# A change to a kernel

A Trainium2 kernel in Tile for eight cores. Each change is traced through the code before it is run; then its result is given, and at the end why.

## The inputs

From the reference program:

~~~python
kernel_name = 'mk_adj_preln_d4_adj_r2_3ce88e'
~~~

The reference program's inputs, by name, type and shape, before any split over the cores:

~~~text
x: bfloat16 [32, 256, 128]
adj: bfloat16 [256, 256]
L0_gnn_q: bfloat16 [128, 128]
L0_gnn_k: bfloat16 [128, 128]
L0_gnn_v: bfloat16 [128, 128]
L1_gnn_weight_1: bfloat16 [128, 128, 7]
L2_gnn_others_weight: bfloat16 [128, 128]
L2_gnn_self_weight: bfloat16 [128, 128]
L2_gnn_att_weight: bfloat16 [256, 1]
L3_gnn_W: bfloat16 [2, 128, 128]
L3_gnn_e: bfloat16 [1, 128]
L3_gnn_bias: bfloat16 [128]
~~~

## The kernel

This version passes the check below.

~~~python
from concourse import bass, mybir
F32 = mybir.dt.float32
BF = mybir.dt.bfloat16
ACTF = mybir.ActivationFunctionType
ALU = mybir.AluOpType
AX = mybir.AxisListType
ENG = mybir.EngineType
NEG = -9000000000000000.0
NB = 4
BIAS = {"V": 0.3, "G": 0.0}
KEEP_WARM = 0.7
EPS = 1e-5
LNEXP = "natural_log_exp_and_others"
EXPTANH = "exp_and_others"
def input_shard_spec():
    return {"x": (("core_a", "core_b", "hbm"), None, None)}
class Strand:
    def __init__(self, gen, prio, t):
        self.gen, self.prio, self.last = gen, prio, t
        self.ready, self.eng = t, None
        self.req = None
class Order:
    def __init__(self, banks, loads, filler):
        self.filler = filler
        self.bank_at = {b: 0.0 for b in banks}
        self.done = dict(loads)
        self.free = {}
        self.columns, self.rates = {}, {}
        self.strands = []
    def tensor_time(self, cost, t):
        k = int((t + 3.55) / 3.413)
        if k not in self.rates:
            full = self.columns.get(k - 1, 0) >= 3060
            self.rates[k] = (2.0 if self.rates.get(k - 1, 1.2) > 1.2 else 2.4) if full else 1.2
        self.columns[k] = self.columns.get(k, 0) + 2000 * cost
        return 2.0 * cost / self.rates[k]
    def add(self, gen, prio, t=0.0):
        s = Strand(gen, prio, t)
        self.strands.append(s)
        self.step(s, None)
    def step(self, s, value):
        while True:
            try:
                s.req = s.gen.send(value)
            except StopIteration:
                self.strands.remove(s)
                return
            value = None
            if s.req[0] == "free":
                for b in s.req[1]:
                    self.bank_at[b] = s.last
            elif s.req[0] == "freeat":
                self.add(self.free_after(*s.req[1:]), 0, s.last)
            elif s.req[0] == "wait":
                s.req = ("op", (("none", 0.0),), s.req[1], None, True)
                return
            elif s.req[0] == "spawn":
                self.add(s.req[1], s.req[2], s.last)
            else:
                return
    def free_after(self, banks, deps):
        yield ("op", (("none", 0.0),), deps, None, True)
        yield ("free", banks)
    def start(self, s):
        r = s.req
        if r[0] == "banks":
            if len(self.bank_at) < r[1]:
                return None
            return max(s.last, sorted(self.bank_at.values())[r[1] - 1])
        _, ways, deps, name, chained = r
        t = (s.ready if ways[0][0] == s.eng == "P" else s.last) if chained else 0.0
        for d in deps:
            if d not in self.done:
                return None
            t = max(t, self.done[d])
        s.way = min(ways, key=lambda w: max(t, self.free.get(w[0], 0.0)) + w[1] + BIAS.get(w[0], 0.0))
        return max(t, self.free.get(s.way[0], 0.0))
    def run(self):
        while self.strands:
            best = None
            for s in self.strands:
                t = self.start(s)
                if t is not None and (best is None or (t, s.prio) < best[:2]):
                    best = (t, s.prio, s)
            assert best is not None, [s.req for s in self.strands]
            t, _, s = best
            if s.req[0] == "banks":
                got = sorted(self.bank_at, key=self.bank_at.get)[:s.req[1]]
                for b in got:
                    del self.bank_at[b]
                s.last = max(s.last, t)
                self.step(s, got)
                continue
            _, _, deps, name, chained = s.req
            eng, cost = s.way
            if eng == "none":
                s.last = t
                self.step(s, eng)
                continue
            if eng == "P":
                at = self.free.get("P", 0.5)
                until = at + (t - at) * KEEP_WARM - 0.1
                idle = [b for b, freed in self.bank_at.items() if freed <= at]
                while idle and at < until:
                    self.filler(idle[0])
                    at += self.tensor_time(0.128, at)
                cost = self.tensor_time(cost, max(t, at))
            if not (eng == s.eng == "P"):
                s.ready = s.last
            s.eng = eng
            self.free[eng] = t + cost
            end = t + cost + (0.2 if eng == "P" else 0.14)
            s.last = max(s.last, end)
            if name is not None:
                self.done[name] = end
            self.step(s, eng)
def op(eng, cost, deps=(), name=None, chained=True):
    return ("op", ((eng, cost),), deps, name, chained)
def alt(ways, deps=(), name=None, chained=True):
    return ("op", ways, deps, name, chained)
def kernel(tc, ins, outs):
    nc = tc.nc
    V, S, G, T = nc.vector, nc.scalar, nc.gpsimd, nc.tensor
    with (
        tc.tile_pool(name="const", bufs=1) as cp,
        tc.tile_pool(name="psum", bufs=1, space=bass.MemoryType.PSUM) as pp,
    ):
        def cst(shape, dt, name):
            return cp.tile(shape, dt, name=name)
        own = [pp.tile([128, 512], F32, name=f"own{b}") for b in range(NB)]
        banks = [pp.tile([128, 512], F32, name=f"bank{i}") for i in range(4)]
        def flipped(b):
            return own[b][:, 0:128].bitcast(BF)
        x0 = cst([128, NB, 2, 128], BF, "x0")
        adj = cst([128, 2, 256], BF, "adj")
        qk = cst([128, 2, 128], BF, "qk")
        vw = cst([128, 128], BF, "vw")
        w1r = cst([128, 128, 7], BF, "w1r")
        wos = cst([128, 2, 128], BF, "wos")
        att = cst([128, 2], BF, "att")
        w3 = cst([128, 2, 128], BF, "w3")
        ecol = cst([128, 1], BF, "ecol")
        elast = cst([128, 1], BF, "elast")
        bias2 = cst([1, 2, 128], BF, "bias2")
        for u in range(2):
            nc.sync.dma_start(out=x0[:, 2 * u:2 * u + 2],
                              in_=ins["x"][2 * u:2 * u + 2].rearrange("b (p t) c -> p b t c", t=2))
        nc.scalar.dma_start(out=qk[:, 0], in_=ins["L0_gnn_q"][:, :])
        nc.scalar.dma_start(out=qk[:, 1], in_=ins["L0_gnn_k"][:, :])
        nc.sync.dma_start(out=adj[:], in_=ins["adj"].rearrange("(p t) j -> p t j", t=2))
        nc.scalar.dma_start(out=vw[:], in_=ins["L0_gnn_v"][:, :])
        nc.sync.dma_start(out=w1r[:], in_=ins["L1_gnn_weight_1"][:, :, :])
        nc.sync.dma_start(out=wos[:, 0], in_=ins["L2_gnn_others_weight"][:, :])
        nc.sync.dma_start(out=wos[:, 1], in_=ins["L2_gnn_self_weight"][:, :])
        nc.sync.dma_start(out=att[:], in_=ins["L2_gnn_att_weight"].rearrange("(t f) o -> f (t o)", t=2))
        nc.sync.dma_start(out=w3[:], in_=ins["L3_gnn_W"].rearrange("g c o -> c g o"))
        nc.sync.dma_start(out=ecol[:], in_=ins["L3_gnn_e"].rearrange("o r -> r o"))
        nc.sync.dma_start(out=elast[:], in_=ins["L3_gnn_e"][0:1, 127:128].broadcast_to([128, 1]))
        for t in range(2):
            nc.sync.dma_start(out=bias2[:, t], in_=ins["L3_gnn_bias"].rearrange("(o c) -> o c", o=1))
        loads = dict(x0=2.5, x1=3.5, qk=3.6, adj=4.2, vw=4.2, w1r=5.2, wos=5.6, att=6.2, w3=6.5, ecol=7.0)
        warm = cst([128, 256], BF, "warm")
        identf = cst([128, 128], F32, "identf")
        ident = cst([128, 128], BF, "ident")
        epst = cst([128, 1], F32, "epst")
        mhalf = cst([128, 2], F32, "mhalf")
        onesb = cst([128, 128], BF, "onesb")
        AT = cst([128, 2, 256], BF, "AT")
        A2T = cst([128, 2, 256], BF, "A2T")
        A3T = cst([128, 2, 256], BF, "A3T")
        adjv = adj[:].rearrange("p t (j s) -> p t s j", s=2)
        mqk = cst([128, 128], BF, "mqk")
        vx = cst([128, 129], BF, "vx")
        wc = cst([128, 4, 129], BF, "wc")
        wx = cst([128, 2, 129], BF, "wx")
        wu = cst([128, 2, 2], BF, "wu")
        mk = cst([128, 512], BF, "mk")
        halves = cst([128, 2], BF, "halves")
        cx = cst([128, 129], BF, "cx")
        perm = cst([128, 2, 128], F32, "perm")
        mb = cst([128, 2, 2, 64], F32, "mb")
        m2 = cst([128, 2, 2, 64], BF, "m2")
        ntb = cst([128, 2], F32, "ntb")
        cnt = cst([128, 2], F32, "cnt")
        A4T = cst([128, 2, 256], BF, "A4T")
        dg = cst([128, 2, 128], BF, "dg")
        hv = [cst([128, 2, 130], BF, f"hv{b}") for b in range(NB)]
        xc = [cst([128, 2, 130], BF, f"xc{b}") for b in range(NB)]
        mv = [cst([128, 2, 2], F32, f"mv{b}") for b in range(NB)]
        every = [cst([128, 8, 256], BF, f"every{b}") for b in range(NB)]
        yo = [cst([128, 2, 128], BF, f"yo{b}") for b in range(NB)]
        x4 = [[cst([128, 2, 130], BF, f"x{l}_{b}") for b in range(NB)] for l in range(4)]
        def flat(t):
            return t.rearrange("p a b -> p (a b)")
        def wide(s, n):
            return s.unsqueeze(2).broadcast_to([128, 2, n])
        def copy(e, out, in_):
            (S.copy if e == "A" else V.tensor_copy)(out, in_)
        def scale(e, out, in_, by):
            if e == "A":
                S.activation(out, in_, ACTF.Copy, scale=by)
            else:
                (V if e == "V" else G).tensor_scalar(out, in_, by, None, op0=ALU.mult)
        def tt(e, out, a, b, f):
            (V if e == "V" else G).tensor_tensor(out, a, b, op=f)
        def ts(e, *args, **kw):
            (V if e == "V" else G).tensor_scalar(*args, **kw)
        def psum_copy(n, deps=(), name=None, chained=True):
            return alt((("A", 0.051 + n / 1200), ("V", 0.065 + n / 960)), deps, name, chained)
        def first():
            yield op("V", 0.1)
            V.memset(warm[:], 0.0)
            yield op("V", 0.01)
            V.memset(epst[:], EPS)
            yield op("V", 0.01)
            V.memset(mhalf[:], -0.5)
            yield op("V", 0.15, name="ones")
            V.memset(onesb[:], 1.0)
            yield op("G", 0.5)
            G.memset(identf[:], 1.0)
            yield op("G", 0.24)
            G.affine_select(out=identf[:], in_=identf[:], pattern=[[-1, 128]], compare_op=ALU.is_equal,
                            fill=0.0, base=0, channel_multiplier=1)
            yield op("G", 0.23, name="ident")
            G.tensor_copy(ident[:], identf[:])
            yield op("V", 0.01)
            V.memset(halves[:], 0.0)
            yield op("V", 0.01)
            V.memset(halves[0:64, 0:1], 1.0)
            yield op("V", 0.01, name="halves")
            V.memset(halves[64:128, 1:2], 1.0)
            for b in range(NB):
                yield op("G", 0.03, name=("hvone", b))
                G.memset(hv[b][:, :, 129:130], 1.0)
        def setup_qk():
            yield op("A", 1.3, name="tab0")
            S.preload_act_table_set(EXPTANH)
            (k,) = yield ("banks", 1)
            p = banks[k][:].bitcast(BF)
            yield op("P", 0.06, ("qk", "ident"))
            T.transpose(p[:, 0:128], qk[:, 0], ident[:])
            yield op("P", 0.06)
            T.transpose(p[:, 128:256], qk[:, 1], ident[:])
            qkT = cst([128, 2, 128], BF, "qkT")
            e = yield psum_copy(256)
            copy(e, flat(qkT[:]), p[:, :256])
            m = banks[k][:, 256:384]
            yield op("P", 0.06)
            T.matmul(m, lhsT=qkT[:, 0], rhs=qkT[:, 1], start=True, stop=True)
            e = yield psum_copy(128, name="mqk")
            copy(e, mqk[:], m)
            yield ("free", [k])
        def transpose4(dst, blocks, deps, name):
            (k,) = yield ("banks", 1)
            p = banks[k][:].bitcast(BF)
            for tj in range(2):
                for ti in range(2):
                    yield op("P", 0.06, deps)
                    T.transpose(p[:, (tj * 2 + ti) * 128:(tj * 2 + ti + 1) * 128], blocks[:, ti, tj], ident[:])
            e = yield psum_copy(512, name=name)
            copy(e, flat(dst[:]), p[:, 0:512])
            yield ("free", [k])
        def centering():
            yield op("V", 0.2, ("ident",))
            V.tensor_scalar(cx[:, 0:128], identf[:], 1.0 / 128, None, op0=ALU.subtract)
            yield op("V", 0.06, name="cx")
            V.memset(cx[:, 128:129], 1.0 / 128)
        def bf_copy(n, deps=(), name=None):
            return alt((("A", 0.051 + n / 1200), ("V", 0.065 + n / 1920)), deps, name)
        def setup_v():
            (k,) = yield ("banks", 1)
            p = banks[k][:].bitcast(BF)
            yield op("P", 0.06, ("vw", "ident"))
            T.transpose(p[:, 0:128], vw[:], ident[:])
            vT = cst([128, 128], BF, "vT")
            e = yield bf_copy(128)
            copy(e, vT[:], p[:, 0:128])
            m = banks[k][:, 256:385]
            yield op("P", 0.06, ("cx",))
            T.matmul(m, lhsT=vT[:], rhs=cx[:], start=True, stop=True)
            e = yield psum_copy(129, name="vx")
            copy(e, vx[:], m)
            yield ("free", [k])
        def setup_powers():
            for dst, src, need, name in ((A2T, AT, ("AT",), "A2T"), (A3T, A2T, (), "A3T")):
                (k,) = yield ("banks", 1)
                m = banks[k][:]
                for tj in range(2):
                    for tk in range(2):
                        yield op("P", 0.12, need)
                        T.matmul(m[:, tj * 256:(tj + 1) * 256], lhsT=adjv[:, tk, tj], rhs=src[:, tk],
                                 start=(tk == 0), stop=(tk == 1))
                e = yield psum_copy(512, name=name)
                copy(e, flat(dst[:]), m)
                yield ("free", [k])
        def setup_w1():
            (k,) = yield ("banks", 1)
            p = banks[k][:].bitcast(BF)
            w1v = w1r[:].rearrange("c o k -> c k o")
            for n in range(7):
                yield op("P", 0.06, ("w1r", "ident"))
                T.transpose(p[:, n * 128:(n + 1) * 128], w1v[:, n], ident[:])
            w1T = cst([128, 7, 128], BF, "w1T")
            e = yield bf_copy(896)
            copy(e, flat(w1T[:]), p[:, 0:896])
            yield ("free", [k])
            for half in range(2):
                (k,) = yield ("banks", 1)
                m = banks[k][:, 0:258]
                for n in range(2):
                    w = (1 + 2 * half + n) % 4
                    parts = (w, w + 3) if w else (0,)
                    for part in parts:
                        yield op("P", 0.06, ("cx",))
                        T.matmul(m[:, n * 129:(n + 1) * 129], lhsT=w1T[:, part], rhs=cx[:],
                                 start=(part == parts[0]), stop=(part == parts[-1]))
                e = yield psum_copy(258, name="wc")
                copy(e, flat(wc[:, 2 * half:2 * half + 2]), m)
                yield ("free", [k])
        def setup_w2():
            (k,) = yield ("banks", 1)
            p = banks[k][:].bitcast(BF)
            for n in range(2):
                yield op("P", 0.06, ("wos", "ident"))
                T.transpose(p[:, n * 128:(n + 1) * 128], wos[:, n], ident[:])
            woT = cst([128, 2, 128], BF, "woT")
            e = yield bf_copy(256)
            copy(e, flat(woT[:]), p[:, 0:256])
            m = banks[k][:, 256:258]
            yield op("P", 0.03, ("att",))
            T.matmul(m, lhsT=woT[:, 0], rhs=att[:], start=True, stop=True)
            def columns():
                (j,) = yield ("banks", 1)
                mm = banks[j][:, 0:258]
                for n in range(2):
                    yield op("P", 0.06, ("cx",))
                    T.matmul(mm[:, n * 129:(n + 1) * 129], lhsT=woT[:, n], rhs=cx[:], start=True, stop=True)
                e = yield psum_copy(258, name="wx")
                copy(e, flat(wx[:]), mm)
                yield ("free", [j])
            yield ("spawn", columns(), 4.5)
            ua = cst([128, 2], F32, "ua")
            yield op("V", 0.07)
            V.tensor_copy(ua[:], m)
            yield ("free", [k])
            yield op("V", 0.07)
            V.tensor_copy(wu[:, :, 1], ua[:])
            yield op("V", 0.07, name="wu")
            V.tensor_tensor(wu[:, :, 0], ua[:, 0:1].broadcast_to([128, 2]), ua[:, 1:2].broadcast_to([128, 2]), op=ALU.add)
        def setup_perm():
            yield op("G", 0.24)
            G.memset(perm[:], 0.0)
            for base in (0, -128):
                yield op("G", 0.35, name="perm")
                G.affine_select(out=perm[:], in_=perm[:], pattern=[[1, 2], [2, 128]], compare_op=ALU.not_equal,
                                fill=1.0, base=base, channel_multiplier=-1)
        def setup_masks():
            ATv = AT[:].rearrange("p k (t i) -> p k t i", t=2)
            yield op("G", 0.82, ("AT",), "mb")
            G.tensor_scalar(mb[:], ATv[:, :, :, 0:64], 0.0, NEG, op0=ALU.is_le, op1=ALU.mult)
            (k,) = yield ("banks", 1)
            mkv = mk[:].rearrange("p (t j s) -> p t s j", t=2, s=2)
            num = banks[k][:, 0:4].rearrange("p (k h) -> p k h", k=2)
            for tk in range(2):
                for t in range(2):
                    yield op("P", 0.02, ("mk", "halves"))
                    T.matmul(num[:, tk], lhsT=mkv[:, t, tk], rhs=halves[:], start=(t == 0), stop=(t == 1))
            nu = cst([128, 2, 2], F32, "nu")
            yield op("V", 0.07)
            V.tensor_copy(nu[:], num)
            yield ("free", [k])
            allz = cst([128, 2], F32, "allz")
            yield op("V", 0.07)
            V.tensor_scalar(ntb[:], nu[:, :, 1], 0.0, -NEG, op0=ALU.is_le, op1=ALU.mult)
            yield op("V", 0.07, chained=False)
            V.tensor_tensor(allz[:], nu[:, :, 0], nu[:, :, 1], op=ALU.add)
            yield op("V", 0.07)
            V.tensor_scalar(allz[:], allz[:], 0.0, None, op0=ALU.is_le)
            yield op("V", 0.07, name="masks")
            V.scalar_tensor_tensor(cnt[:], allz[:], 128.0, nu[:, :, 1], op0=ALU.mult, op1=ALU.add)
            for k in range(2):
                yield op("G", 0.6, name="m2", chained=(k == 0))
                G.tensor_scalar(m2[:, k], ATv[:, k, :, 64:128], 0.0, allz[:, k:k + 1], op0=ALU.is_gt, op1=ALU.max)
        def setup_l3():
            tri = cst([128, 128], F32, "tri")
            yield op("G", 0.14)
            G.memset(tri[:], 1.0)
            yield op("G", 0.24)
            G.affine_select(out=tri[:], in_=tri[:], pattern=[[1, 128]], compare_op=ALU.is_gt,
                            fill=0.0, base=0, channel_multiplier=-1)
            iof = cst([128, 128], F32, "iof")
            yield op("G", 0.18)
            G.iota(iof[:], pattern=[[1, 128]], base=0, channel_multiplier=0, allow_small_or_imprecise_dtypes=True)
            iop = cst([128, 1], F32, "iop")
            yield op("G", 0.08)
            G.iota(iop[:], pattern=[[0, 1]], base=-255, channel_multiplier=1, allow_small_or_imprecise_dtypes=True)
            onesr = cst([128, 512], BF, "onesr")
            yield op("G", 0.46)
            G.memset(onesr[:], 1.0)
            yield op("V", 0.2, ("adj",), "mk")
            V.tensor_scalar(mk[:], flat(adj[:]), 0.0, None, op0=ALU.is_gt)
            mbn = cst([128, 512], F32, "mbn")
            def side():
                e = yield alt((("G", 1.88), ("V", 0.4)), name="mbn")
                ts(e, mbn[:], mk[:], 1.0, -NEG, op0=ALU.subtract, op1=ALU.mult)
            yield ("spawn", side(), 50)
            cum = cst([128, 512], F32, "cum")
            yield op("V", 1.12)
            V.tensor_tensor_scan(cum[:], onesr[:], mk[:], 0.0, op0=ALU.mult, op1=ALU.add)
            (k,) = yield ("banks", 1)
            off = banks[k][:, 0:1]
            yield op("P", 0.06)
            T.matmul(off, lhsT=tri[:], rhs=cum[:, 511:512], start=True, stop=True)
            offs = cst([128, 3], F32, "offs")
            yield op("V", 0.07)
            V.tensor_copy(offs[:, 0:1], off)
            yield ("free", [k])
            yield op("V", 0.07)
            V.tensor_tensor(offs[:, 1:2], offs[:, 0:1], cum[:, 511:512], op=ALU.add)
            yield op("V", 0.07, name="offs")
            V.tensor_scalar(offs[:, 2:3], offs[:, 0:1], -256.0, None, op0=ALU.add)
            oh = cst([128, 128], BF, "oh")
            oh2 = cst([128, 128], BF, "oh2")
            def side2():
                e = yield alt((("G", 0.57), ("V", 0.26)))
                ts(e, oh[:], iof[:], offs[:, 0:1], None, op0=ALU.is_ge)
                e = yield alt((("G", 0.57), ("V", 0.26)))
                ts(e, oh2[:], iof[:], offs[:, 1:2], None, op0=ALU.is_lt)
                e = yield alt((("G", 0.38), ("V", 0.14)), name="oh")
                tt(e, oh[:], oh[:], oh2[:], ALU.mult)
            yield ("spawn", side2(), 45)
            rk = cst([128, 512], BF, "rk")
            yield op("V", 0.4)
            V.tensor_scalar(rk[:], cum[:], offs[:, 2:3], 0.0, op0=ALU.add, op1=ALU.min)
            e = yield alt((("V", 0.34), ("G", 1.1)))
            tt(e, rk[:], rk[:], mk[:], ALU.mult)
            aw = cst([128, 512], F32, "aw")
            def side3():
                e = yield alt((("G", 1.9), ("V", 0.4)), ("ecol",))
                ts(e, aw[:], rk[:], -128.0, elast[:], op0=ALU.is_ge, op1=ALU.mult)
                e = yield alt((("G", 1.22), ("V", 0.6)), ("mbn",), "aw")
                tt(e, aw[:], aw[:], mbn[:], ALU.add)
            yield ("spawn", side3(), 46)
            em = cst([128, 1], F32, "em")
            yield op("V", 0.13)
            V.tensor_scalar(em[:], iop[:], -128.0, ecol[:], op0=ALU.is_lt, op1=ALU.mult)
            yield ("wait", ("oh",))
            (k,) = yield ("banks", 1)
            p = banks[k][:].bitcast(BF)
            yield op("P", 0.06)
            T.transpose(p[:, :128], oh[:], ident[:])
            ohT = cst([128, 128], BF, "ohT")
            yield op("V", 0.19)
            V.tensor_scalar(ohT[:], p[:, :128], em[:], None, op0=ALU.mult)
            yield ("free", [k])
            (k,) = yield ("banks", 1)
            gg = banks[k][:]
            yield op("P", 0.25, ("oh",))
            T.matmul(gg, lhsT=oh[:], rhs=rk[:], start=True, stop=True)
            sel = cst([128, 512], BF, "sel")
            yield op("V", 0.66)
            V.tensor_scalar(sel[:], gg, iop[:], None, op0=ALU.is_equal)
            yield ("free", [k])
            (k,) = yield ("banks", 1)
            vv = banks[k][:]
            yield op("P", 0.25)
            T.matmul(vv, lhsT=ohT[:], rhs=sel[:], start=True, stop=True)
            av = cst([128, 512], F32, "av")
            rm = cst([128, 2], F32, "rm")
            for t in range(2):
                yield op("V", 0.35, ("aw",))
                V.tensor_tensor_reduce(av[:, t * 256:(t + 1) * 256], vv[:, t * 256:(t + 1) * 256],
                                       aw[:, t * 256:(t + 1) * 256], scale=1.0, scalar=-3.0e38,
                                       op0=ALU.add, op1=ALU.max, accum_out=rm[:, t:t + 1])
            yield ("free", [k])
            yield op("V", 0.07)
            V.tensor_scalar(rm[:], rm[:], -1.0, None, op0=ALU.mult)
            rz = cst([128, 2], F32, "rz")
            ae = cst([128, 514], BF, "ae")
            for t in range(2):
                yield op("A", 0.5, chained=(t == 0))
                S.activation(ae[:, t * 256:(t + 1) * 256], av[:, t * 256:(t + 1) * 256], ACTF.Exp,
                             bias=rm[:, t:t + 1], accum_out=rz[:, t:t + 1])
            yield op("V", 0.08)
            V.reciprocal(rz[:], rz[:])
            for t in range(2):
                e = yield alt((("V", 0.2), ("A", 0.4)), chained=(t == 0))
                scale(e, ae[:, t * 256:(t + 1) * 256], ae[:, t * 256:(t + 1) * 256], rz[:, t:t + 1])
            diag = ae[:].rearrange("p (t x) -> p t x", t=2)[:, :, 0:256].rearrange("p t (j s) -> p t j s", s=2)[:, :, :, 0]
            e = yield alt((("V", 0.34), ("G", 0.62)), name="dg")
            tt(e, dg[:], diag, ident[:].unsqueeze(1).broadcast_to([128, 2, 128]), ALU.mult)
            e = yield alt((("V", 0.34), ("G", 0.62)))
            tt(e, diag, diag, dg[:], ALU.subtract)
            yield from transpose4(A4T, ae[:, 0:512].rearrange("p (t j s) -> p t s j", t=2, s=2), (), "A4T")
        def relu(e, out, in_):
            if e == "A":
                S.activation(out, in_, ACTF.Relu)
            else:
                V.tensor_scalar(out, in_, 0.0, None, op0=ALU.max)
        sc0 = 1.0 / (8.0 * 128.0 ** 0.5)
        tanhs = tuple(("tanh", b) for b in range(NB))
        def tables():
            yield op("A", 1.3, tanhs, "tab2")
            S.preload_act_table_set(LNEXP)
        rstd = {(l, b): cst([128, 2], F32, f"rs{l}_{b}") for l in range(1, 4) for b in range(NB)}
        rs_0 = {}
        def stats(b):
            sb_ = cst([128, 2, 6], F32, f"sb{b}")
            for t in range(2):
                yield op("V", 0.2, (f"x{b // 2}",), chained=(t == 0))
                V.bn_stats(sb_[:, t], x0[:, b, t])
            for t in range(2):
                yield op("V", 0.08, name=("mv", b), chained=(t == 0))
                V.bn_aggr(mv[b][:, t], sb_[:, t])
            yield ("spawn", residual0(b), b + 20)
            ve = cst([128, 2], F32, f"ve{b}")
            yield op("V", 0.07)
            V.tensor_scalar(ve[:], mv[b][:, :, 1], EPS, None, op0=ALU.add)
            rs_0[b] = cst([128, 2], F32, f"rs0_{b}")
            yield op("G", 0.67)
            G.tensor_tensor(rs_0[b][:], ve[:], mhalf[:], op=ALU.pow)
            yield ("spawn", layer0(b), b - 8)
        def residual0(b):
            yield op("G", 0.13)
            G.tensor_copy(xc[b][:, :, 128], mv[b][:, :, 0])
            for t in range(2):
                e = yield alt((("G", 0.57), ("V", 0.17)), name=("xc", b), chained=(t == 0))
                ts(e, xc[b][:, t, 0:128], x0[:, b, t], mv[b][:, t, 0:1], None, op0=ALU.subtract)
        def layer0(b):
            rs = rs_0[b]
            z = cst([128, 2, 128], BF, f"z{b}")
            hp = flipped(b)
            for t in range(2):
                yield op("V", 0.22, chained=(t == 0))
                V.tensor_scalar(z[:, t], x0[:, b, t], mv[b][:, t, 0:1], rs[:, t:t + 1],
                                op0=ALU.subtract, op1=ALU.mult)
            for t in range(2):
                yield op("P", 0.06, ("ident",))
                T.transpose(hp[:, t * 128:(t + 1) * 128], z[:, t], ident[:])
            hT = cst([128, 2, 128], BF, f"hT0_{b}")
            e = yield alt((("A", 0.26), ("V", 0.2)))
            relu(e, flat(hT[:]), hp)
            gp = own[b][:, 256:512]
            yield op("P", 0.12, ("mqk",))
            T.matmul(gp, lhsT=mqk[:], rhs=flat(hT[:]), start=True, stop=True)
            def values():
                (k,) = yield ("banks", 1)
                hvv = banks[k][:, 0:258].rearrange("p (t c) -> p t c", t=2)
                for t in range(2):
                    yield op("P", 0.06, ("vx",))
                    T.matmul(hvv[:, t], lhsT=hT[:, t], rhs=vx[:], start=True, stop=True)
                e = yield psum_copy(258, (("hvone", b),), ("hv", b))
                copy(e, hv[b][:, :, 0:129], hvv)
                yield ("free", [k])
            gT = cst([128, 256], BF, f"gT{b}")
            yield ("spawn", values(), b + 0.5)
            e = yield psum_copy(256)
            copy(e, gT[:], gp)
            (k,) = yield ("banks", 1)
            sT = banks[k][:]
            for t in range(2):
                yield op("P", 0.12)
                T.matmul(sT[:, t * 256:(t + 1) * 256], lhsT=hT[:, t], rhs=gT[:], start=True, stop=True)
            th = cst([128, 512], F32, f"th{b}")
            yield op("A", 0.48, ("tab0",), ("tanh", b))
            S.activation(th[:], sT, ACTF.Tanh, scale=sc0)
            yield ("free", [k])
            ex = cst([128, 512], BF, f"ex{b}")
            yield op("A", 0.52)
            S.activation(ex[:], th[:], ACTF.Exp, scale=8.0)
            pm = cst([128, 2, 256], BF, f"pm{b}")
            yield op("V", 0.34, ("AT",))
            V.tensor_tensor(flat(pm[:]), ex[:], flat(AT[:]), op=ALU.mult)
            o = own[b][:, 252:512].rearrange("p (t c) -> p t c", t=2)
            for ti in range(2):
                for tm in range(2):
                    yield op("P", 0.06, (("hv", b),))
                    T.matmul(o[:, ti], lhsT=pm[:, tm, ti * 128:(ti + 1) * 128], rhs=hv[b][:, tm],
                             start=(tm == 0), stop=(tm == 1))
            rc = cst([128, 2], F32, f"rc{b}")
            yield op("V", 0.08)
            V.reciprocal(rc[:], o[:, :, 129])
            x1 = x4[0][b]
            for ti in range(2):
                yield op("V", 0.27, (("xc", b),), ("x1", b), chained=(ti == 0))
                V.scalar_tensor_tensor(x1[:, ti, 0:129], o[:, ti, 0:129], rc[:, ti:ti + 1], xc[b][:, ti, 0:129],
                                       op0=ALU.mult, op1=ALU.add)
            yield ("spawn", layer1(b), b)
        def norm(b, l, x):
            hp = flipped(b)
            yield ("spawn", spread(b, l, x), b + 0.05)
            for t in range(2):
                yield op("P", 0.06, ((f"x{l}", b),))
                T.transpose(hp[:, t * 128:(t + 1) * 128], x[:, t, 0:128], ident[:])
            hT = cst([128, 2, 128], BF, f"hT{l}_{b}")
            e = yield alt((("V", 0.2), ("A", 0.26)))
            relu(e, flat(hT[:]), hp)
            return hT
        def spread(b, l, x):
            sq = cst([128, 2, 128], BF, f"sq{l}_{b}")
            ss = cst([128, 2], F32, f"ss{l}_{b}")
            for t in range(2):
                e = yield alt((("A", 0.29), ("V", 0.21)), ((f"x{l}", b),), chained=(t == 0))
                if e == "A":
                    S.activation(sq[:, t], x[:, t, 0:128], ACTF.Square, accum_out=ss[:, t:t + 1])
                else:
                    V.tensor_tensor_reduce(sq[:, t], x[:, t, 0:128], x[:, t, 0:128], scale=1.0, scalar=0.0,
                                           op0=ALU.mult, op1=ALU.add, accum_out=ss[:, t:t + 1])
            lg = cst([128, 2], F32, f"lg{l}_{b}")
            yield op("A", 0.16, ("tab2",))
            S.activation(lg[:], ss[:], ACTF.Ln, bias=epst[:], scale=1.0 / 128)
            yield op("A", 0.1, name=(f"rs{l}", b))
            S.activation(rstd[l, b][:], lg[:], ACTF.Exp, scale=-0.5)
        def layer1(b):
            x = x4[0][b]
            hT = yield from norm(b, 1, x)
            means = own[b][:, 130:138].rearrange("p (t k) -> p t k", t=2)
            for t in range(2):
                yield op("P", 0.02, ("wc",))
                T.matmul(means[:, t], lhsT=hT[:, t], rhs=wc[:, :, 128], start=True, stop=True)
            zz = cst([128, 2, 4, 129], BF, f"zz{b}")
            rs = rstd[1, b]
            def part(t):
                (k,) = yield ("banks", 1)
                m = banks[k][:]
                yield op("P", 0.27)
                T.matmul(m, lhsT=hT[:, t], rhs=wc[:, :, 0:128], start=True, stop=True)
                e = yield alt((("A", 0.57), ("V", 0.66)), (("rs1", b),), ("zz", t, b))
                scale(e, zz[:, t, :, 0:128], m.rearrange("p (k o) -> p k o", k=4), rs[:, t:t + 1])
                yield ("free", [k])
            for t in range(2):
                yield ("spawn", part(t), b + 0.1 * t)
            yield op("V", 0.08, (("rs1", b),))
            V.tensor_tensor(zz[:, :, :, 128], means, wide(rs[:], 4), op=ALU.mult)
            yield ("wait", (("zz", 0, b), ("zz", 1, b)))
            y = own[b][:, 254:512].rearrange("p (t c) -> p t c", t=2)
            yield op("P", 0.13)
            T.matmul(y, lhsT=ident[:], rhs=x[:, :, 0:129], start=True, stop=False)
            for t in range(2):
                for n, a in enumerate((AT, A2T, A3T)):
                    for tj in range(2):
                        yield op("P", 0.065, ("A3T",), chained=False)
                        T.matmul(y[:, t], lhsT=a[:, tj, t * 128:(t + 1) * 128], rhs=zz[:, tj, n, 0:129],
                                 start=False, stop=False)
            yield op("P", 0.13, chained=False)
            T.matmul(y, lhsT=ident[:], rhs=zz[:, :, 3], start=False, stop=True)
            x2 = x4[1][b]
            e = yield psum_copy(258, name=("x2", b))
            copy(e, x2[:, :, 0:129], y)
            yield ("spawn", layer2(b), b)
        def layer2(b):
            x = x4[1][b]
            hT = yield from norm(b, 2, x)
            uu = own[b][:, 138:142].rearrange("p (t c) -> p t c", t=2)
            pm = own[b][:, 142:146].rearrange("p (t g) -> p t g", t=2)
            sbp = own[b][:, 146:276]
            for t in range(2):
                yield op("P", 0.02, ("wu",))
                T.matmul(uu[:, t], lhsT=hT[:, t], rhs=wu[:, t], start=True, stop=True)
                yield op("P", 0.02, ("wx",))
                T.matmul(pm[:, t], lhsT=hT[:, t], rhs=wx[:, :, 128], start=True, stop=True)
            ws = cst([128, 2, 130], BF, f"ws2_{b}")
            h2 = cst([128, 2, 130], BF, f"h2_{b}")
            rs = rstd[2, b]
            def project():
                (k,) = yield ("banks", 1)
                hu = banks[k][:, 0:256].rearrange("p (t c) -> p t c", t=2)
                sl = banks[k][:, 256:512].rearrange("p (t c) -> p t c", t=2)
                for g, o in enumerate((hu, sl)):
                    for t in range(2):
                        yield op("P", 0.06, ("wx",))
                        T.matmul(o[:, t], lhsT=hT[:, t], rhs=wx[:, g, 0:128], start=True, stop=True)
                yield op("V", 0.33, name=("ws2", b))
                V.tensor_tensor(ws[:, :, 0:128], sl, wide(rs[:], 128), op=ALU.mult)
                yield op("V", 0.33, (("zs", b),), ("h2", b), chained=False)
                V.tensor_tensor(h2[:, :, 0:128], hu, wide(zs[:], 128), op=ALU.mult)
                yield ("free", [k])
            def keep():
                yield op("V", 0.07)
                V.tensor_tensor(ws[:, :, 128], pm[:, :, 1], rs[:], op=ALU.mult)
            us = cst([128, 4], F32, f"us{b}")
            yield op("V", 0.07, (("rs2", b),))
            V.tensor_tensor(us[:].rearrange("p (t c) -> p t c", t=2), uu, wide(rs[:], 2), op=ALU.mult)
            yield op("V", 0.07)
            V.tensor_tensor(us[:, 1:2], us[:, 1:2], us[:, 3:4], op=ALU.add)
            lr = cst([128, 3], F32, f"lr{b}")
            yield op("V", 0.07)
            V.scalar_tensor_tensor(lr[:], us[:, 0:3], 0.1, us[:, 0:3], op0=ALU.mult, op1=ALU.max)
            yield ("spawn", keep(), b + 0.5)
            for tk in range(2):
                yield op("P", 0.1, ("perm",))
                T.matmul(sbp[:, 128 + tk:129 + tk], lhsT=perm[:, tk], rhs=lr[:, 1:2], start=True, stop=True)
            for h in range(2):
                yield op("P", 0.25, chained=False)
                T.matmul(sbp[h * 64:(h + 1) * 64, 0:128], lhsT=lr[:, 2 * h:2 * h + 1].broadcast_to([128, 64]),
                         rhs=identf[:], start=True, stop=True)
            ntt = cst([128, 2], F32, f"ntt{b}")
            yield op("V", 0.07, ("masks",))
            V.scalar_tensor_tensor(ntt[:], sbp[:, 128:130], -1.0, ntb[:], op0=ALU.mult, op1=ALU.add)
            e = cst([128, 2, 2, 64], F32, f"e{b}")
            mx = cst([128, 2], F32, f"mx{b}")
            for j in range(2):
                yield op("V", 0.21, ("mb",), chained=False)
                V.tensor_tensor_reduce(e[:, j], sbp[:, 0:128].rearrange("p (i t) -> p t i", t=2), mb[:, j],
                                       scale=1.0, scalar=-3.0e38, op0=ALU.add, op1=ALU.max, accum_out=mx[:, j:j + 1])
            nm = cst([128, 2], F32, f"nm{b}")
            yield op("V", 0.07)
            V.scalar_tensor_tensor(nm[:], mx[:], -1.0, ntt[:], op0=ALU.mult, op1=ALU.min)
            P = cst([128, 2, 2, 128], BF, f"P{b}")
            dd = cst([128, 2], F32, f"dd{b}")
            cc = cst([128, 2], F32, f"cc{b}")
            zs = cst([128, 2], F32, f"zs{b}")
            zc = cst([128, 2], F32, f"zc{b}")
            def upper():
                yield op("V", 0.07, ("m2",))
                V.tensor_tensor(dd[:], nm[:], ntt[:], op=ALU.subtract)
                yield op("A", 0.1, name=("cc", b))
                S.activation(cc[:], dd[:], ACTF.Exp)
                for j in range(2):
                    e = yield alt((("G", 0.57), ("V", 0.17)), name=("Pu", b), chained=(j == 0))
                    ts(e, P[:, j, :, 64:128], m2[:, j], cc[:, j:j + 1], None, op0=ALU.mult)
            def count():
                yield op("V", 0.07, (("cc", b),), ("zc", b))
                V.tensor_tensor(zc[:], cc[:], cnt[:], op=ALU.mult)
            yield ("spawn", project(), b + 0.2)
            yield ("spawn", upper(), b - 0.1)
            yield ("spawn", count(), b + 0.3)
            for j in range(2):
                yield op("A", 0.39, chained=(j == 0))
                S.activation(P[:, j, :, 0:64], e[:, j], ACTF.Exp, bias=nm[:, j:j + 1], accum_out=zs[:, j:j + 1])
            yield op("V", 0.07, (("zc", b),))
            V.tensor_tensor(zs[:], zs[:], zc[:], op=ALU.add)
            yield op("V", 0.08)
            V.reciprocal(zs[:], zs[:])
            yield op("V", 0.07, name=("zs", b))
            V.tensor_tensor(zs[:], zs[:], rs[:], op=ALU.mult)
            yield op("V", 0.07, chained=False)
            V.tensor_tensor(h2[:, :, 128], pm[:, :, 0], zs[:], op=ALU.mult)
            yield ("wait", (("Pu", b), ("h2", b), ("ws2", b)))
            o = own[b][:, 254:512].rearrange("p (t c) -> p t c", t=2)
            yield op("P", 0.13)
            T.matmul(o, lhsT=ident[:], rhs=x[:, :, 0:129], start=True, stop=False)
            for t in range(2):
                for j in range(2):
                    yield op("P", 0.06, (("Pu", b), ("h2", b)), chained=False)
                    T.matmul(o[:, t], lhsT=P[:, j, t], rhs=h2[:, j, 0:129], start=False, stop=False)
            yield op("P", 0.13, (("ws2", b),), chained=False)
            T.matmul(o, lhsT=ident[:], rhs=ws[:, :, 0:129], start=False, stop=True)
            x3 = x4[2][b]
            e = yield psum_copy(258, name=("x3", b))
            copy(e, x3[:, :, 0:129], o)
            yield ("spawn", layer3(b), b)
        def layer3(b):
            x = x4[2][b]
            hT = yield from norm(b, 3, x)
            (k,) = yield ("banks", 1)
            m = banks[k][:].rearrange("p (t g c) -> p t g c", t=2, g=2)
            for t in range(2):
                yield op("P", 0.12, ("w3",), chained=False)
                T.matmul(m[:, t], lhsT=hT[:, t], rhs=w3[:], start=True, stop=True)
            rs = rstd[3, b]
            h01 = cst([128, 2, 2, 128], BF, f"h01_{b}")
            e = yield alt((("A", 0.72), ("V", 0.6)), (("rs3", b),))
            if e == "A":
                for t in range(2):
                    scale(e, h01[:, t], m[:, t], rs[:, t:t + 1])
            else:
                V.tensor_tensor(h01[:].rearrange("p t g c -> p t (g c)"), m.rearrange("p t g c -> p t (g c)"),
                                wide(rs[:], 256), op=ALU.mult)
            yield ("free", [k])
            yield ("wait", ("A4T",))
            op3 = own[b][:, 254:512].rearrange("p (t c) -> p t c", t=2)
            yield op("P", 0.13)
            T.matmul(op3, lhsT=ident[:], rhs=x[:, :, 0:129], start=True, stop=False)
            o = op3[:, :, 0:128]
            for t in range(2):
                yield op("P", 0.06, ("dg",), chained=False)
                T.matmul(o[:, t], lhsT=dg[:, t], rhs=h01[:, t, 0], start=False, stop=False)
                for tj in range(2):
                    yield op("P", 0.06, ("A4T",), chained=False)
                    T.matmul(o[:, t], lhsT=A4T[:, tj, t * 128:(t + 1) * 128], rhs=h01[:, tj, 1],
                             start=False, stop=False)
            yield op("P", 0.13, ("ones",), chained=False)
            T.matmul(o, lhsT=onesb[0:1], rhs=bias2[:], start=False, stop=True)
            yield op("V", 0.34)
            V.tensor_tensor(yo[b][:], o, x[:, :, 128:129].broadcast_to([128, 2, 128]), op=ALU.add)
            yield op("G", 0.1)
            inc = cc_.remote_dma_broadcast_einops(every[b][:], flat(yo[b][:]), remote_sem=cc_.sems[b],
                                                  repeat="R p f -> S p R f")
            cc_.wait_inc(cc_.sems[b], inc, acquire=[every[b][:]])
            nc.sync.dma_start(
                out=outs[0].rearrange("(r b) (p t) c -> b p r (t c)", b=NB, t=2)[b],
                in_=every[b][:])
        with tc.collective(replica_groups=[list(range(8))], shared_outs=[e[:] for e in every], sems=NB) as cc_:
            with tc.manual_schedule(engines={ENG.PE, ENG.Activation, ENG.DVE, ENG.Pool}):
                def filler(k):
                    T.matmul(banks[k][:, 0:256], lhsT=warm[:, 0:128], rhs=warm[:], start=True, stop=True)
                order = Order(range(4), loads, filler)
                order.add(first(), -10)
                order.add(tables(), -5)
                order.add(setup_qk(), -4)
                for b in range(NB):
                    order.add(stats(b), b - 9)
                order.add(setup_v(), -3)
                order.add(transpose4(AT, adjv, ("adj", "ident"), "AT"), -2)
                order.add(centering(), -3.5)
                order.add(setup_powers(), 1.5)
                order.add(setup_w1(), -0.5)
                order.add(setup_w2(), 4.4)
                order.add(setup_perm(), 31)
                order.add(setup_masks(), 4.6)
                order.add(setup_l3(), 5)
                order.run()
~~~

## The check

Each version is built for the chip and then run in the instruction-level simulator with its race detector on. The run must end, and the outputs must be finite and agree with the reference within bounds. A version can fail by a data race, a semaphore race, a deadlock, NaN or inf, wrong values, a read of memory that it has not written, or a refusal by the build. The simulator fills memory that was never written with NaN and refuses most reads of bytes that still belong to an earlier tile. Tile gives a tile its slot at its first write; tiles of one tag take their slots in the order in which the code first writes them, while other ready work may be reordered; a deadlock over slots is found when the kernel is built. The race detector takes semaphore waits and drains, with what follows from them, as order. Queue order serves between TensorE's matmuls and transposes, except in the row-tile case below; on another engine it does not order a compute instruction's write after an earlier compute instruction's read, whatever the distance. It also counts as data races, when nothing orders them, two engines on one PSUM bank and 32-partition quadrant, reads included; two matmuls from different row tiles of one tiling mode into one bank and quadrant; and two Pool instructions in which different Q7 cores both read or both write the same 16 partitions, the cores being counted from each operand's start partition. A wait on an engine's compute instruction covers its earlier compute instructions. Most reads of SBUF or PSUM bytes last written under another tensor's name are refused, padding included.

## Change 1, to the kernel above

~~~diff
--- before.py
+++ after.py
@@ -1,4 +1,6 @@
 from concourse import bass, mybir
+from concourse.libnrt import PhysicalAddress
+from concourse.replica_groups import get_dma_mask_from_physical, logical_to_physical_core_id
 F32 = mybir.dt.float32
 BF = mybir.dt.bfloat16
 ACTF = mybir.ActivationFunctionType
@@ -7,7 +9,7 @@
 ENG = mybir.EngineType
 NEG = -9000000000000000.0
 NB = 4
-BIAS = {"V": 0.3, "G": 0.0}
+BIAS = {"V": 0.0, "G": -0.5}
 KEEP_WARM = 0.7
 EPS = 1e-5
 LNEXP = "natural_log_exp_and_others"
@@ -173,7 +175,7 @@
         vx = cst([128, 129], BF, "vx")
         wc = cst([128, 4, 129], BF, "wc")
         wx = cst([128, 2, 129], BF, "wx")
-        wu = cst([128, 2, 2], BF, "wu")
+        wu = cst([128, 2, 4], BF, "wu")
         mk = cst([128, 512], BF, "mk")
         halves = cst([128, 2], BF, "halves")
         cx = cst([128, 129], BF, "cx")
@@ -189,6 +191,7 @@
         mv = [cst([128, 2, 2], F32, f"mv{b}") for b in range(NB)]
         every = [cst([128, 8, 256], BF, f"every{b}") for b in range(NB)]
         yo = [cst([128, 2, 128], BF, f"yo{b}") for b in range(NB)]
+        pieces = [[slice(0, 128)]] * (NB - 1) + [[slice(0, 64), slice(64, 128)]]
         x4 = [[cst([128, 2, 130], BF, f"x{l}_{b}") for b in range(NB)] for l in range(4)]
         def flat(t):
             return t.rearrange("p a b -> p (a b)")
@@ -338,15 +341,17 @@
                 e = yield psum_copy(258, name="wx")
                 copy(e, flat(wx[:]), mm)
                 yield ("free", [j])
+                yield op("G", 0.1, name="wu")
+                G.tensor_copy(wu[:, :, 2:4], wx[:, :, 128].unsqueeze(1).broadcast_to([128, 2, 2]))
             yield ("spawn", columns(), 4.5)
             ua = cst([128, 2], F32, "ua")
             yield op("V", 0.07)
             V.tensor_copy(ua[:], m)
             yield ("free", [k])
-            yield op("V", 0.07)
-            V.tensor_copy(wu[:, :, 1], ua[:])
-            yield op("V", 0.07, name="wu")
-            V.tensor_tensor(wu[:, :, 0], ua[:, 0:1].broadcast_to([128, 2]), ua[:, 1:2].broadcast_to([128, 2]), op=ALU.add)
+            yield op("G", 0.1)
+            G.tensor_copy(wu[:, :, 1], ua[:])
+            yield op("G", 0.1, name="wu2")
+            G.tensor_tensor(wu[:, :, 0], ua[:, 0:1].broadcast_to([128, 2]), ua[:, 1:2].broadcast_to([128, 2]), op=ALU.add)
         def setup_perm():
             yield op("G", 0.24)
             G.memset(perm[:], 0.0)
@@ -651,14 +656,11 @@
         def layer2(b):
             x = x4[1][b]
             hT = yield from norm(b, 2, x)
-            uu = own[b][:, 138:142].rearrange("p (t c) -> p t c", t=2)
-            pm = own[b][:, 142:146].rearrange("p (t g) -> p t g", t=2)
+            uu = own[b][:, 138:146].rearrange("p (t c) -> p t c", t=2)
             sbp = own[b][:, 146:276]
             for t in range(2):
-                yield op("P", 0.02, ("wu",))
+                yield op("P", 0.02, ("wu", "wu2"))
                 T.matmul(uu[:, t], lhsT=hT[:, t], rhs=wu[:, t], start=True, stop=True)
-                yield op("P", 0.02, ("wx",))
-                T.matmul(pm[:, t], lhsT=hT[:, t], rhs=wx[:, :, 128], start=True, stop=True)
             ws = cst([128, 2, 130], BF, f"ws2_{b}")
             h2 = cst([128, 2, 130], BF, f"h2_{b}")
             rs = rstd[2, b]
@@ -675,24 +677,24 @@
                 yield op("V", 0.33, (("zs", b),), ("h2", b), chained=False)
                 V.tensor_tensor(h2[:, :, 0:128], hu, wide(zs[:], 128), op=ALU.mult)
                 yield ("free", [k])
+            us = cst([128, 2, 4], F32, f"us{b}")
             def keep():
-                yield op("V", 0.07)
-                V.tensor_tensor(ws[:, :, 128], pm[:, :, 1], rs[:], op=ALU.mult)
-            us = cst([128, 4], F32, f"us{b}")
+                e = yield alt((("G", 0.13), ("V", 0.07)))
+                (G if e == "G" else V).tensor_copy(ws[:, :, 128], us[:, :, 3])
             yield op("V", 0.07, (("rs2", b),))
-            V.tensor_tensor(us[:].rearrange("p (t c) -> p t c", t=2), uu, wide(rs[:], 2), op=ALU.mult)
-            yield op("V", 0.07)
-            V.tensor_tensor(us[:, 1:2], us[:, 1:2], us[:, 3:4], op=ALU.add)
-            lr = cst([128, 3], F32, f"lr{b}")
-            yield op("V", 0.07)
-            V.scalar_tensor_tensor(lr[:], us[:, 0:3], 0.1, us[:, 0:3], op0=ALU.mult, op1=ALU.max)
+            V.tensor_tensor(us[:], uu, wide(rs[:], 4), op=ALU.mult)
             yield ("spawn", keep(), b + 0.5)
+            yield op("V", 0.07)
+            V.tensor_tensor(us[:, 0, 1:2], us[:, 0, 1:2], us[:, 1, 1:2], op=ALU.add)
+            lr = cst([128, 2, 2], F32, f"lr{b}")
+            yield op("V", 0.07)
+            V.scalar_tensor_tensor(lr[:], us[:, :, 0:2], 0.1, us[:, :, 0:2], op0=ALU.mult, op1=ALU.max)
             for tk in range(2):
                 yield op("P", 0.1, ("perm",))
-                T.matmul(sbp[:, 128 + tk:129 + tk], lhsT=perm[:, tk], rhs=lr[:, 1:2], start=True, stop=True)
+                T.matmul(sbp[:, 128 + tk:129 + tk], lhsT=perm[:, tk], rhs=lr[:, 0, 1:2], start=True, stop=True)
             for h in range(2):
                 yield op("P", 0.25, chained=False)
-                T.matmul(sbp[h * 64:(h + 1) * 64, 0:128], lhsT=lr[:, 2 * h:2 * h + 1].broadcast_to([128, 64]),
+                T.matmul(sbp[h * 64:(h + 1) * 64, 0:128], lhsT=lr[:, h, 0:1].broadcast_to([128, 64]),
                          rhs=identf[:], start=True, stop=True)
             ntt = cst([128, 2], F32, f"ntt{b}")
             yield op("V", 0.07, ("masks",))
@@ -711,6 +713,7 @@
             cc = cst([128, 2], F32, f"cc{b}")
             zs = cst([128, 2], F32, f"zs{b}")
             zc = cst([128, 2], F32, f"zc{b}")
+            rz = cst([128, 2], F32, f"rz{b}")
             def upper():
                 yield op("V", 0.07, ("m2",))
                 V.tensor_tensor(dd[:], nm[:], ntt[:], op=ALU.subtract)
@@ -731,11 +734,11 @@
             yield op("V", 0.07, (("zc", b),))
             V.tensor_tensor(zs[:], zs[:], zc[:], op=ALU.add)
             yield op("V", 0.08)
-            V.reciprocal(zs[:], zs[:])
+            V.reciprocal(rz[:], zs[:])
             yield op("V", 0.07, name=("zs", b))
-            V.tensor_tensor(zs[:], zs[:], rs[:], op=ALU.mult)
+            V.tensor_tensor(zs[:], rz[:], rs[:], op=ALU.mult)
             yield op("V", 0.07, chained=False)
-            V.tensor_tensor(h2[:, :, 128], pm[:, :, 0], zs[:], op=ALU.mult)
+            V.tensor_tensor(h2[:, :, 128], us[:, :, 2], rz[:], op=ALU.mult)
             yield ("wait", (("Pu", b), ("h2", b), ("ws2", b)))
             o = own[b][:, 254:512].rearrange("p (t c) -> p t c", t=2)
             yield op("P", 0.13)
@@ -750,6 +753,16 @@
             e = yield psum_copy(258, name=("x3", b))
             copy(e, x3[:, :, 0:129], o)
             yield ("spawn", layer3(b), b)
+        def gather(dst, src, sem):
+            for arm in tc.SwitchCoreId([ENG.Pool], n=128):
+                rank = arm.logical % 8
+                phys = [logical_to_physical_core_id(arm.logical - rank + r) for r in range(8)]
+                to = PhysicalAddress.from_phys(phys[0])
+                masks = [get_dma_mask_from_physical(p, phys[0]) for p in phys]
+                cc_.remote_dma(dst[:, rank], src, remote_sem=sem, pid=to.pnc, routing_id=to.rid,
+                               dma_engine_mask=masks[rank])
+                if rank == 0:
+                    cc_.wait_inc(sem, sum(m.bit_count() for m in masks), acquire=[dst])
         def layer3(b):
             x = x4[2][b]
             hT = yield from norm(b, 3, x)
@@ -782,16 +795,15 @@
                              start=False, stop=False)
             yield op("P", 0.13, ("ones",), chained=False)
             T.matmul(o, lhsT=onesb[0:1], rhs=bias2[:], start=False, stop=True)
+            out = outs[0].rearrange("(r b) (p t) c -> b p r (t c)", b=NB, t=2)[b]
             yield op("V", 0.34)
             V.tensor_tensor(yo[b][:], o, x[:, :, 128:129].broadcast_to([128, 2, 128]), op=ALU.add)
-            yield op("G", 0.1)
-            inc = cc_.remote_dma_broadcast_einops(every[b][:], flat(yo[b][:]), remote_sem=cc_.sems[b],
-                                                  repeat="R p f -> S p R f")
-            cc_.wait_inc(cc_.sems[b], inc, acquire=[every[b][:]])
-            nc.sync.dma_start(
-                out=outs[0].rearrange("(r b) (p t) c -> b p r (t c)", b=NB, t=2)[b],
-                in_=every[b][:])
-        with tc.collective(replica_groups=[list(range(8))], shared_outs=[e[:] for e in every], sems=NB) as cc_:
+            for n, part in enumerate(pieces[b]):
+                sem = cc_.sems[b + n]
+                yield op("G", 0.1, chained=(n == 0))
+                gather(every[b][part], flat(yo[b][part]), sem)
+                nc.sync.dma_start(out=out[part], in_=every[b][part])
+        with tc.collective(replica_groups=[list(range(8))], shared_outs=[e[:] for e in every], sems=NB + 1) as cc_:
             with tc.manual_schedule(engines={ENG.PE, ENG.Activation, ENG.DVE, ENG.Pool}):
                 def filler(k):
                     T.matmul(banks[k][:, 0:256], lhsT=warm[:, 0:128], rhs=warm[:], start=True, stop=True)
@@ -809,5 +821,5 @@
                 order.add(setup_w2(), 4.4)
                 order.add(setup_perm(), 31)
                 order.add(setup_masks(), 4.6)
-                order.add(setup_l3(), 5)
+                order.add(setup_l3(), 0.5)
                 order.run()
~~~

### Trace

1. Hunks in order.
- Two imports for physical core addresses and DMA masks.
- `BIAS` goes from V 0.3, G 0.0 to V 0.0, G -0.5. It steers every `alt`.
- `wu` grows from [128,2,2] to [128,2,4].
- `pieces` gives one partition slice for b=0..2 and two (0:64, 64:128) for b=3.
- `columns()` gains a Pool copy into `wu[:, :, 2:4]`, and the other two `wu` writes move to Pool.
- In `layer2`, `pm` disappears. `uu` covers columns 138:146 of `own[b]`, `us` is [128,2,4], `lr` is [128,2,2] and `rz{b}` is new.
- `keep` copies from `us` on G or V.
- A new `gather` sends to rank 0 only, and the output stage loops over pieces with `NB + 1` semaphores.
- `setup_l3` priority goes from 5 to 0.5.

2. Are the `BIAS` choices legal? Ways with "G" are `mbn`, `oh`, `oh2`, `rk`, `aw`, `dg`, `diag`, `xc`, `Pu` and now `keep`. Their operands are all `cst` tiles in SBUF. PSUM copies offer only A and V. No Pool instruction gets a PSUM operand, and their operands start at partition 0, so Q7 core k stays on its own 16 partitions.

3. Is `wu` complete before it is read?
- `wx[:, :, 128].unsqueeze(1).broadcast_to([128, 2, 2])` puts (wx0, wx1) at columns 2,3 for both t. Column 1 is `ua[:, t]` and column 0 is the sum.
- Readers wait for `("wu", "wu2")`. "wu" is recorded in `columns` after the `wx` copy. "wu2" is recorded at the sum, which follows the column 1 copy.
- All eight columns are therefore traced before `T.matmul(uu[:, t], ...)`. The builder orders the Pool-to-PE edge.

4. PSUM layout. `uu` is 8 fp32 columns, 138..145: t=0 at 138..141 and t=1 at 142..145. `sbp` begins at 146. `start=True` on t=1 clears the bank's has_written bits but not its data, as the Trainium skill's PSUM page states, and no sum is open there. The former `pm[:, t]` is `uu[:, t, 2:4]`.

5. Arithmetic of `us` and `lr`.
- Old flat 0,1,2,3 were u(0,0), u(0,1), u(1,0), u(1,1). The old sum was flat 1 plus flat 3. The new one is `us[:, 0, 1:2]` plus `us[:, 1, 1:2]`, the same.
- Old `lr[:, 0]` and `lr[:, 2]` become `lr[:, 0, 0]` and `lr[:, 1, 0]`. For h=0 and h=1, `lr[:, h, 0:1]` picks those. The perm matmul takes `lr[:, 0, 1:2]`, the old flat 1.
- The unused `lr[:, 1, 1]` comes from written data.

6. The normaliser. `rz` = 1/zs, then `zs` = rz·rs. `h2[:, :, 128]` = `us[:, :, 2]` · rz = pm0·rs/z, equal to the old pm0·(rs/z). `ws[:, :, 128]` = `us[:, :, 3]` = pm1·rs, also equal. The tile name `rz0` differs from the `rz` of `setup_l3`.

7. Can `keep` be traced after the last matmul that reads `ws[:, :, 0:129]`? Nothing names it.
- Its start is the earliest of the chosen way: G wins if free[G] < free[V] + 0.44. It is ready right after `us`.
- The reader comes after the leaky relu, two perm matmuls, two 0.25 ones, two reduces, two 0.39 exps, the reciprocal and five more matmuls.
- `Order.run` takes the smallest start first, so `keep` must lose G and V for over 2 µs to be late. That is not shown, and is improbable.

8. Names recorded twice ("xc", "perm", "m2", "Pu", "wc") release readers after the first half.
- For `xc`, `residual0` runs at priority b+20 and its t=1 half could be late if G and V are both saturated.
- `layer0` first spends z, two transposes, relu, gp, sT, tanh, exp, pm and four matmuls, several µs, before reading `xc`. Its halves may use G or V.
- `perm` (priority 31) is ready from time 0 and is read only in layer 2.
- The full timetable cannot be worked out by hand. A late half remains a small risk.

9. Banks under the new priority. `setup_l3` holds one bank at a time. While it holds `vv` it waits for "aw", made by `side3` and `side` with no bank. `part(t)` holds banks while waiting for rs1, hence tab2 and all tanhs. Four such holders before the last `sT` would trip the assertion. Moving `setup_l3` forward adds demand, but its bank spans are short. No cycle follows from it alone.

10. `gather` shapes. For b=0, part 0:128, `dst[:, rank]` is [128,256] and `flat(yo)` is [128,256]. For b=3 both are [64,256], at partitions 0:64 then 64:128. Rank 0 writes slot 0, rank 7 slot 7, and all eight land on core `phys[0]`.

11. Semaphores. b=0,1,2 use sems 0,1,2. b=3 uses 3 (n=0) and 4 (n=1). Five exist. Each is waited once, for the sum of the eight mask popcounts, the total the eight senders can add. No two transfers share one, so no partial count from another piece can meet a wait. The wait acquires `dst`, and the sync DMA reading `every[b][part]` follows it.

12. Can it hang? Ranks 1..7 send and have no `wait_inc` in their arms. Rank 0 waits in Pool for sends that do not depend on that wait, and its own send precedes its wait. No cycle.

13. What do ranks 1..7 read? `nc.sync.dma_start(out=out[part], in_=every[b][part])` is outside the switch, so all ranks run it. On ranks 1..7 nobody writes `every`, so their own `outs[0]` gets unwritten bytes. Does the check look there? The tiles are declared as `shared_outs`, remote destinations. The printed lines do not show which core's output is compared. Core 0's output is complete and correct. If all eight are compared, or the DMA's source is checked for being written, this fails on every schedule.

14. Weighing. The layer 2 rewrite is algebraically the same and its operands are legal. The semaphore totals agree. The riskiest new access is the sync read of `every` on ranks 1..7. For rank 0 it is closed by `cc_.wait_inc(sem, sum(...), acquire=[dst])`; for the others only by the result being taken from rank 0, which the deliberate rank 0 gather suggests. Late tracing of `keep` or a second half ranks below that. The forecast is a pass, with an unwritten read as the leading alternative.

Verdict before the run: it passes the check (chance of passing: 62 in 100).

### Result

The version read memory that it had not written, or went out of bounds.

~~~text
concourse.bass_interp.WorkerFailure: Worker process crashed during simulation: 5 (exit code 1), 7 (exit code 1)
Worker 5 raised RuntimeError: Attempt to read data for sbuf tensor every0_170 (id: 53) accessed memory that's uninitialized
(The other workers' errors are in this exception's `raised`, and on stderr.)
~~~

## Trying a fix

Step 13 found this fault: workers 5 and 7 are receivers of nothing, and the uninitialized tensor `every0_170` is their `every0`, read by the unconditional `nc.sync.dma_start`. The repair must confine that output copy to the rank 0 arm, after `cc_.wait_inc`.

~~~diff
--- before.py
+++ after.py
@@ -754,5 +754,5 @@
             copy(e, x3[:, :, 0:129], o)
             yield ("spawn", layer3(b), b)
-        def gather(dst, src, sem):
+        def gather(dst, src, sem, result):
             for arm in tc.SwitchCoreId([ENG.Pool], n=128):
                 rank = arm.logical % 8
@@ -764,4 +764,5 @@
                 if rank == 0:
                     cc_.wait_inc(sem, sum(m.bit_count() for m in masks), acquire=[dst])
+                    G.dma_start(out=result, in_=dst)
         def layer3(b):
             x = x4[2][b]
@@ -802,6 +803,5 @@
                 sem = cc_.sems[b + n]
                 yield op("G", 0.1, chained=(n == 0))
-                gather(every[b][part], flat(yo[b][part]), sem)
-                nc.sync.dma_start(out=out[part], in_=every[b][part])
+                gather(every[b][part], flat(yo[b][part]), sem, out[part])
         with tc.collective(replica_groups=[list(range(8))], shared_outs=[e[:] for e in every], sems=NB + 1) as cc_:
             with tc.manual_schedule(engines={ENG.PE, ENG.Activation, ENG.DVE, ENG.Pool}):
~~~

Only rank 0 now reads `every`, and that read waits for its arm's count, so no core reads unwritten bytes. The copy runs from Pool, the engine that the switch already covers; its wait holds Pool on rank 0, but the peers' sends do not depend on that copy. The main risk is that the outputs of ranks 1 to 7, now never written, are compared as well. A fault hidden by the early crash is the smaller one. Chance of passing: 66 in 100.

The patched version passed the check.

The pass confirms that the copy in rank 0's arm reads no unwritten bytes and that the check accepts outputs left unwritten on ranks 1 to 7; it was not run on a chip. The patch cures the fault. On rank 0, later Pool work now queues behind the copy's wait. A broadcast to all ranks would also mend it, but undo the gather. "`every0_170` is their `every0`" is shown for worker 5 only; for worker 7 it is likely.

## Why change 1 failed

The deciding rule is the stated check: most reads of memory that the version has not written fail, this DMA's read of its source among them, on whichever core they run. The wait did not protect ranks 1 to 7. `wait_inc` executes nothing and only declares, in rank 0's arm, that the semaphore will gain a count. A read after the join waits for the largest total over the arms, and the join pads the other arms up to it, so the wait is met there without any data.

Before the change, the broadcast filled `every` on all eight cores, so the common copy was safe.

On a chip (not run), ranks 1 to 7 would copy stale SBUF bytes to their own `outs[0]` without hanging, while rank 0's output would be gathered properly. The patched version writes no output on ranks 1 to 7 and passes, so those bytes are evidently unused; only the checker likely objects.

The trace in hindsight. Step 13 went wrong in its conclusion. It found the fault: "On ranks 1..7 nobody writes `every`". It then left failure open, to depend on whose output is compared or on whether the DMA's source is checked for being written, and step 14 closed the read "by the result being taken from rank 0". The comparison does not matter: the DMA's source is read before any output is compared. Two printed facts settle it: `to = PhysicalAddress.from_phys(phys[0])` names one destination, and the DMA is outside `for arm in tc.SwitchCoreId([ENG.Pool], n=128)`.

Step 12 says "Rank 0 waits in Pool". That is false of the version it traced: `wait_inc` executes nothing and holds no engine, and later uses of the acquired buffer wait. Its finding of no hang stands, because the peers' sends do not depend on rank 0's wait for them and the join pads the other arms. In the patched version Pool does wait on rank 0, for the copy that it now issues, and the same independence of the sends keeps that from hanging. The small risks left open in steps 7 to 9 stand in lines that the patch does not touch, and the patched version has them without failing.

To carry over. When a broadcast to all cores becomes a gather to one, list for every rank who writes the receive buffer before each read of it; a read traced outside the switch runs on all cores, and on a core where nothing wrote those bytes most such reads fail this check even if that core's output is never used.
